# A change to a kernel

A Trainium2 kernel in Tile. Each change is traced through the code before it is run; then its result is given, and at the end why.

## The inputs

The reference program's inputs, by name, type and shape:

~~~text
x: float32 [32, 64, 256]
cond_1024: float32 [32, 256]
L0_cond_Wx: float32 [256, 1024]
L0_cond_Wh: float32 [256, 1024]
L0_cond_b: float32 [1024]
L0_ffn_k0: bool [512, 1024]
L0_ffn_k1: bool [1024, 1024]
L0_ffn_k2: bool [1024, 256]
L0_ffn_s0: float32 []
L0_ffn_s1: float32 []
L0_ffn_s2: float32 []
~~~

## The kernel

This version passes the check below.

~~~python
from collections import deque
from contextlib import ExitStack
import concourse.bass as bass
import concourse.tile as tile
from concourse import mybir
from concourse.bass import ts
from concourse._compat import with_exitstack
F32 = mybir.dt.float32
F32R = mybir.dt.float32r
U8 = mybir.dt.uint8
AF = mybir.ActivationFunctionType
ALU = mybir.AluOpType
PSUM = bass.MemoryType.PSUM
@with_exitstack
def lstm_ffn(ctx: ExitStack, tc: tile.TileContext, x, cond, wx_d, wh_d, b_d, k0_d, k1_d, k2_d, s0_d, s1_d, s2_d, out):
    nc = tc.nc
    P = 128
    N, T, D = x.shape
    H = cond.shape[1]
    G = 4 * H
    NQ = 4
    HQ = H // NQ
    F0 = k0_d.shape[1]
    F1 = k1_d.shape[1]
    FC0, FC1 = F0 // P, F1 // P
    SB = 16
    NB = T // SB
    TB = SB * N
    SH = 4
    AHEAD = 12
    X_STEPS = 21
    FIRST_CHORE = 2
    W2_STEP = 24
    WARM_UP = 8
    SUM_STEP = 28
    const = ctx.enter_context(tc.tile_pool(name="const", bufs=1))
    wpool = ctx.enter_context(tc.tile_pool(name="wx", bufs=1))
    xpool = ctx.enter_context(tc.tile_pool(name="x", bufs=4))
    gpool = ctx.enter_context(tc.tile_pool(name="xg", bufs=28))
    apool = ctx.enter_context(tc.tile_pool(name="act", bufs=24))
    hpool = ctx.enter_context(tc.tile_pool(name="hist", bufs=2))
    cell = ctx.enter_context(tc.tile_pool(name="cell", bufs=2))
    upool = ctx.enter_context(tc.tile_pool(name="bits", bufs=4))
    ps_g = ctx.enter_context(tc.tile_pool(name="ps_g", bufs=1, space=PSUM))
    ps_f = ctx.enter_context(tc.tile_pool(name="ps_f", bufs=4, space=PSUM))
    ps_o = ctx.enter_context(tc.tile_pool(name="ps_o", bufs=2, space=PSUM))
    ctx.enter_context(tc.manual_schedule())
    def act(shape, dtype, name):
        return apool.tile(shape, dtype, tag="act", name=name)
    xq = {}
    def load_x(i, half, engines, part=slice(0, SB // 2)):
        if part.start == 0:
            xq[i, half] = xpool.tile([P, SB // 2, HQ], F32, tag="x", name=f"x{i}_{half}")
        t0 = i * SB + half * (SB // 2)
        for q in range(NQ):
            engines[q % len(engines)].dma_start(
                out=xq[i, half][q * N : (q + 1) * N, part],
                in_=x[:, t0 + part.start : t0 + part.stop, ts(q, HQ)],
            )
    bias_tile = const.tile([P, 352], F32, name="bias")
    bias = bias_tile[:, : 4 * HQ].rearrange("p (g j) -> p g j", g=4)
    wh = const.tile([P, 2, G], F32, name="wh")
    wx = wpool.tile([P, 2, G], F32, tag="wx", name="wx")
    w0 = const.tile([P, 2, F0], F32R, name="w0")
    w1 = const.tile([P, FC0, F1], F32R, name="w1")
    w2 = const.tile([P, 2, FC1, P], F32R, name="w2")
    warm = const.tile([P, 40], F32, name="warm")
    nc.vector.memset(warm, 0.0)
    idle = const.tile([P, 512], mybir.dt.bfloat16, name="idle")
    nc.vector.memset(idle, 0.0)
    first = warm[:, 4 : 4 + N]
    nc.vector.memset(first[:1], 1.0)
    b_row = [act([P, 2, H], F32, f"b_row{i}") for i in range(2)]
    for t in b_row:
        nc.vector.memset(t, 0.0)
    def load_gates(t, w_d, pair, engines, chunks=slice(0, 2)):
        w_rows = w_d.rearrange("(p b) g -> p b g", b=2)
        cols = ts(pair, 2 * H)
        if len(engines) == 1:
            halves = [slice(0, P)]
        else:
            halves = [slice(0, P // 2), slice(P // 2, P)]
        for engine, half in zip(engines, halves):
            engine.dma_start(out=t[half, chunks, cols], in_=w_rows[half, chunks, cols])
    both = [nc.sync, nc.scalar]
    load_x(0, 0, both)
    for k in range(2):
        for pair, engine in enumerate(both):
            load_gates(wx, wx_d, pair, [engine], slice(k, k + 1))
    load_x(0, 1, both)
    for pair in range(2):
        load_gates(wh, wh_d, pair, both)
    nc.scalar.activation(warm[:, 1:2], warm[:, :1], AF.Sigmoid)
    h_first = const.tile([P, HQ], F32, name="h_first")
    nc.gpsimd.dma_start(out=h_first, in_=cond.rearrange("n (q j) -> q n j", q=NQ))
    b_rows = b_d.rearrange("(o g h) -> o g h", o=1, g=4)
    for i in range(2):
        nc.gpsimd.dma_start(out=b_row[i][:1], in_=b_rows[:, ts(i, 2)])
    scales = []
    for i, s_d in enumerate((s0_d, s1_d, s2_d)):
        s = const.tile([P, 1], F32, name=f"s{i}")
        nc.gpsimd.dma_start(out=s, in_=s_d.partition_broadcast(P))
        scales.append(s)
    load_x(1, 0, [nc.sync])
    load_x(1, 1, [nc.sync])
    k0_rows = k0_d.rearrange("(s p b) g -> s p b g", s=2, b=2)
    k0_bits = []
    for i in range(2):
        t = act([P, 2, F0], U8, f"k0_{i}")
        nc.sync.dma_start(out=t, in_=k0_rows[i])
        k0_bits.append(t)
    sgn2, nsgn2, nsgn = [], [], []
    for i, s in enumerate(scales[:2]):
        g2 = const.tile([P, 1], F32, name=f"sgn2_{i}")
        nc.gpsimd.tensor_scalar(g2, s, 0.0, 4.0, ALU.is_ge, ALU.mult)
        nc.gpsimd.tensor_scalar(g2, g2, -2.0, 0.0, ALU.add, ALU.add)
        gn2 = const.tile([P, 1], F32, name=f"nsgn2_{i}")
        nc.gpsimd.tensor_scalar(gn2, g2, -1.0, 0.0, ALU.mult, ALU.add)
        gn = const.tile([P, 1], F32, name=f"nsgn_{i}")
        nc.gpsimd.tensor_scalar(gn, g2, -0.5, 0.0, ALU.mult, ALU.add)
        sgn2.append(g2)
        nsgn2.append(gn2)
        nsgn.append(gn)
    total = const.tile([P, 1], F32, name="total")
    nc.gpsimd.tensor_tensor(total, scales[0], sgn2[0], ALU.mult)
    nc.gpsimd.tensor_tensor(total, total, scales[1], ALU.mult)
    nc.gpsimd.tensor_tensor(total, total, sgn2[1], ALU.mult)
    nc.gpsimd.tensor_tensor(total, total, scales[2], ALU.mult)
    minus1 = const.tile([P, 1], F32, name="minus1")
    nc.gpsimd.memset(minus1, -1.0)
    k1_rows = k1_d.rearrange("(k p) f -> k p f", p=P)
    k2_rows = k2_d.rearrange("(k p) f -> p k f", p=P)
    bits = {}
    def load_bits(i):
        if i >= FC0 + 2:
            return
        t = bits[i] = upool.tile([P, 1024], U8, tag="bits", name=f"bits{i}")
        if i < FC0:
            nc.sync.dma_start(out=t, in_=k1_rows[i])
        else:
            nc.sync.dma_start(out=t.rearrange("p (k f) -> p k f", k=4), in_=k2_rows[:, ts(i - FC0, 4), :])
    def make_w0(k, half):
        cols = ts(half, F0 // 2)
        tmp = act([P, F0 // 2], F32, f"w0t{k}{half}")
        nc.scalar.activation(tmp, k0_bits[0][:, k, cols], AF.Identity, scale=sgn2[0])
        return lambda: nc.vector.scalar_tensor_tensor(
            w0[:, k, cols], k0_bits[1][:, k, cols], nsgn2[0], tmp, ALU.mult, ALU.add
        )
    def make_w1(k):
        nc.scalar.activation(w1[:, k, :], bits[k], AF.Identity, bias=nsgn[1], scale=sgn2[1])
        load_bits(4 + k)
    def make_w2(k, m):
        nc.scalar.activation(
            w2[:, m, ts(k, 4)].rearrange("p k (q j) -> p k q j", q=NQ),
            bits[FC0 + k].rearrange("p (k q m j) -> p m k q j", k=4, q=NQ, m=2)[:, m],
            AF.Identity,
            bias=minus1,
            scale=2.0,
        )
    xT = {}
    def turn_x(i, half, part=slice(0, SB // 2)):
        if part.start == 0:
            xT[i, half] = act([P, SB // 2, 2, N], F32, f"xT{i}_{half}")
        nc.vector.transpose(
            xT[i, half][:, part], xq[i, half][:, part].rearrange("p t (j b) -> p t b j", b=2)
        )
    wx_q = wx.rearrange("p k (g q j) -> p k q g j", g=4, q=NQ)
    wh_q = wh.rearrange("p k (g q j) -> p k q g j", g=4, q=NQ)
    xg = {}
    load = [0]
    left_over = [2]
    turns = deque()
    def x_part(p, t, k, slots, start):
        i, s = divmod(t, SB // 2)
        for q in range(NQ):
            nc.tensor.matmul(
                p[q * N : (q + 1) * N, t % 2, slots],
                xT[i // 2, i % 2][:, s, k, :],
                wx_q[:, k, q, slots],
                start=start,
                stop=False,
                skip_group_check=True,
            )
    def x_bank(t):
        return ps_f.tile([P, 2, 4, HQ], F32, tag="pf", name=f"px{t}")
    def evict_x(p, t):
        xg[t] = gpool.tile([P, 2, 4 * HQ], F32, tag="xg", name=f"xg{t}")
        b = bias.rearrange("p g j -> p (g j)").unsqueeze(1).to_broadcast([P, 2, 4 * HQ])
        load[0] += 1
        nc.vector.tensor_tensor(xg[t], p.rearrange("p t g j -> p t (g j)"), b, ALU.add)
    def next_x(half):
        if half < 2 * NB:
            load[0] += 1
            turn_x(*divmod(half, 2))
            if half + 4 < 2 * NB:
                load_x(*divmod(half + 4, 2), [nc.sync])
    def x_products(t0, t1):
        for t in range(t0, t1, 2):
            p = x_bank(t)
            for s in range(2):
                for k in range(2):
                    start = s == 0 and k == 0
                    passes = min(left_over[0], 2)
                    if passes == 1:
                        x_part(p, t + s, k, slice(0, 2), start)
                        yield 1
                        x_part(p, t + s, k, slice(2, 4), False)
                    else:
                        x_part(p, t + s, k, slice(0, 4), start)
                    if s == 1 and k == 1:
                        evict_x(p, t)
                        half, left = divmod(t + 2, SB // 2)
                        if left == 2 and half + 1 < 2 * NB:
                            turns.append(half + 1)
                        if left == 6 and turns:
                            next_x(turns.popleft())
                    yield passes
    hist, hparts = {}, {}
    gate_banks = [ps_g.tile([P, TB], F32, tag=f"gates{i}", name=f"gates{i}") for i in range(2)]
    gates = [g[:, : 2 * HQ].rearrange("p (g j) -> p g j", j=HQ) for g in gate_banks]
    def gates_from_h(t, hT):
        for i, g in enumerate(gates):
            for k in range(2):
                for q in range(NQ):
                    nc.tensor.matmul(
                        g[q * N : (q + 1) * N],
                        hT[:, k, :],
                        wh_q[:, k, q, ts(i, 2)],
                        start=False,
                        stop=(k == 1),
                        skip_group_check=True,
                    )
    def gates_from_x(t):
        x_t = xg[t // 2 * 2][:, t % 2].rearrange("p (g j) -> p g j", g=4)
        for i, g in enumerate(gates):
            nc.scalar.copy(g, x_t[:, ts(i, 2)])
    def cell_step(t, c):
        sig = cell.tile([P, 3, HQ], F32, tag="sig", name=f"sig{t}")
        cand = cell.tile([P, HQ], F32, tag="cand", name=f"cand{t}")
        nc.scalar.activation(sig[:, 0:2, :], gates[0], AF.Sigmoid)
        nc.scalar.activation(cand, gates[1][:, 1], AF.Tanh)
        nc.scalar.activation(sig[:, 2, :], gates[1][:, 0], AF.Sigmoid)
        kept = cell.tile([P, HQ], F32, tag="kept", name=f"kept{t}")
        nc.vector.tensor_mul(kept, sig[:, 1, :], c)
        new = cell.tile([P, HQ], F32, tag="new", name=f"new{t}")
        nc.vector.tensor_mul(new, sig[:, 0, :], cand)
        c = cell.tile([P, HQ], F32, tag="c", name=f"c{t}")
        nc.vector.tensor_add(c, kept, new)
        th = cell.tile([P, HQ], F32, tag="th", name=f"th{t}")
        nc.scalar.activation(th, c, AF.Tanh)
        h = cell.tile([P, HQ], F32, tag="h", name=f"h{t}")
        nc.vector.tensor_mul(h, sig[:, 2, :], th)
        i, s = divmod(t, SH)
        if s == 0:
            hist[i] = hpool.tile([P, 2, SH * N], F32, tag="hist", name=f"hist{i}")
        hT = hist[i][:, :, ts(s, N)]
        nc.vector.transpose(hT, h.rearrange("p (j b) -> p b j", b=2))
        if t + 1 < T:
            gates_from_x(t + 1)
        return c, hT
    def split_h(i):
        b, s = divmod(i, SB // SH)
        if s == 0:
            hparts[b] = (
                hpool.tile([P, 2, TB], F32R, tag="hhi", name=f"hhi{b}"),
                hpool.tile([P, 2, TB], F32R, tag="hlo", name=f"hlo{b}"),
            )
        hi, lo = (p[:, :, ts(s, SH * N)] for p in hparts[b])
        full = hist.pop(i)
        nc.scalar.copy(hi, full)
        nc.vector.tensor_tensor(lo, full, hi, ALU.subtract)
    def evict(p, name):
        hi, lo = (act([P, TB], F32R, f"{name}{s}") for s in "hl")
        load[0] += 1
        nc.scalar.activation(hi, p, AF.Relu)
        nc.vector.scalar_tensor_tensor(lo, p, 0.0, hi, ALU.max, ALU.subtract)
        return hi, lo
    def output(b, po):
        for half in range(2):
            o = act([P, SB // 2, 2, 32], F32, f"o{b}_{half}")
            for m in range(2):
                turn_out(o, po[m][:, ts(half, TB // 2)], m)
                yield
            o = o.rearrange("p t m j -> p t (m j)")
            scale_out(o, xq[b, half])
            store(b, half, o, [nc.sync])
            yield
    def store(b, half, o, engines):
        t0 = b * SB + half * (SB // 2)
        for q in range(NQ):
            engines[q % len(engines)].dma_start(
                out=out[:, t0 : t0 + SB // 2, ts(q, HQ)], in_=o[q * N : (q + 1) * N]
            )
    def turn_out(o, p, m):
        nc.vector.transpose(o[:, :, m, :], p.rearrange("p (t n) -> p t n", n=N))
    def scale_out(o, res):
        nc.vector.scalar_tensor_tensor(o, o, total, res, ALU.mult, ALU.add)
    K2, F2, CB = FC0 // 2, F1 // 2, TB // 2
    sums = {}
    def make_sum(s, k):
        a11, a21 = w1[:, k, :F2], w1[:, k, F2:]
        a12, a22 = w1[:, K2 + k, :F2], w1[:, K2 + k, F2:]
        if s == 4:
            if k == 0:
                sums[s] = wpool.tile([P, K2, F2], F32R, tag="wx", name="s4")
            t = sums[s][:, k]
        else:
            t = gpool.tile([P, F2], F32R, tag="xg", name=f"s{s}_{k}")
        in0, in1, op = {
            1: (a21, a22, ALU.add),
            2: (sums.get((1, k)), a11, ALU.subtract),
            3: (a11, a21, ALU.subtract),
            4: (a12, sums.get((2, k)), ALU.subtract),
        }[s]
        nc.vector.tensor_tensor(t, in0, in1, op)
        sums[s, k] = t
    def parts(pool, tag, name):
        return [pool.tile([P, 2, CB], F32R, tag=tag, name=f"{name}{s}") for s in "hl"]
    def last_block(b):
        hi, lo = hparts.pop(b)
        full, b11, b2, t, a1 = [], {}, {}, {}, {}
        t2 = hpool.tile([P, K2, CB], F32, tag="hlo", name="t2")
        u = hpool.tile([P, 2, 2, CB], F32, tag="hhi", name="u")
        def quarter(i, k):
            return {1: full[k][:, 0], 2: t2[:, k], 3: full[k][:, 1], 4: full[K2 + k][:, 0]}[i]
        def differ(i, k):
            in0, in1 = {
                1: (full[k][:, 1], full[k][:, 0]),
                2: (full[K2 + k][:, 1], full[k][:, 0]),
                3: (full[K2 + k][:, 1], full[k][:, 1]),
                4: (full[K2 + k][:, 0], t2[:, k]),
            }[i]
            nc.vector.tensor_tensor(quarter(i, k), in0, in1, ALU.subtract)
        def split(i, k):
            if k % 2 == 0:
                t[i, k // 2] = parts(gpool, "xg", f"t{i}_{k}")
            h, l = (a[:, k % 2] for a in t[i, k // 2])
            nc.scalar.copy(h, quarter(i, k))
            nc.vector.tensor_tensor(l, quarter(i, k), h, ALU.subtract)
        def side(i):
            return lambda k, n: t[i, k // 2][n][:, k % 2]
        def product(bank, pair, a, b, first, last):
            for i in range(2):
                for k in range(K2):
                    for n in range(2):
                        nc.tensor.matmul(
                            bank[pair][:, i],
                            a(k)[:, ts(2 * pair + i, P)],
                            b(k, n),
                            start=first and i == 0 and k == 0 and n == 0,
                            stop=last and k == K2 - 1 and n == 1,
                            skip_group_check=True,
                        )
        def bank(name):
            return [ps_f.tile([P, 2, CB], F32, tag="pf", name=f"{name}{pair}") for pair in range(2)]
        def take(rows, half, pair, p):
            h, l = parts(apool, "act", f"c{rows}{half}_{pair}")
            nc.scalar.activation(h, p, AF.Relu)
            nc.vector.scalar_tensor_tensor(l, p, 0.0, h, ALU.max, ALU.subtract)
            for i in range(2):
                a1[rows * K2 + 2 * pair + i, half] = h[:, i], l[:, i]
        def take_sum(rows, half, pair, p, c):
            nc.vector.tensor_tensor(c, p, c, ALU.add)
            take(rows, half, pair, c)
        for m in range(FC0):
            p = ps_f.tile([P, TB], F32, tag="pf", name=f"p0_{b}_{m}")
            for n, (k, a) in enumerate(((0, hi), (0, lo), (1, hi), (1, lo))):
                nc.tensor.matmul(p, w0[:, k, ts(m, P)], a[:, k, :], start=(n == 0), stop=(n == 3))
            f = act([P, 2, CB], F32, f"f_{m}")
            full.append(f)
            nc.scalar.activation(f.rearrange("p c n -> p (c n)"), p, AF.Relu)
            if m < K2:
                if m % 2 == 0:
                    b11[m // 2] = parts(apool, "act", f"b11_{m}")
                h, l = (t[:, m % 2] for t in b11[m // 2])
                f = f[:, 0]
            else:
                b2[m - K2] = h, l = parts(apool, "act", f"b2_{m}")
            nc.scalar.copy(h, f)
            nc.vector.tensor_tensor(l, f, h, ALU.subtract)
            if m > K2:
                for i in (1, 2):
                    differ(i, m - K2 - 1)
            yield
        for half in range(2):
            load_x(b, half, [nc.sync])
        for i in (1, 2):
            differ(i, K2 - 1)
        x = bank("x")
        q = [g.rearrange("p (i n) -> p i n", i=2) for g in gate_banks]
        for pair in range(2):
            product(x, pair, lambda k: w1[:, k, :F2], lambda k, n: b11[k // 2][n][:, k % 2], True, False)
            nc.scalar.copy(q[pair], x[pair])
            for k in range(2):
                split(2, 2 * pair + k)
        for pair in range(2):
            product(x, pair, lambda k: w1[:, K2 + k, :F2], lambda k, n: b2[k][n][:, 0], False, True)
        for k in range(K2):
            split(1, k)
        for pair in range(2):
            take(0, 0, pair, x[pair])
        for pair in range(2):
            product(q, pair, lambda k: sums[2, k], side(2), False, False)
        nc.scalar.copy(u[:, 0], q[0])
        for i in (3, 4):
            for k in range(K2):
                differ(i, k)
            for k in range(K2):
                split(i, k)
            if i == 3:
                nc.scalar.copy(u[:, 1], q[1])
        v = [act([P, 2, CB], F32, f"v{pair}") for pair in range(2)]
        for pair in range(2):
            product(q, pair, lambda k: sums[1, k], side(1), False, False)
            nc.scalar.copy(v[pair], q[pair])
        r = bank("r")
        for pair in range(2):
            product(r, pair, lambda k: sums[3, k], side(3), True, False)
        for pair in range(2):
            take_sum(1, 1, pair, r[pair], v[pair])
        for pair in range(2):
            product(r, pair, lambda k: w1[:, K2 + k, F2:], side(4), False, True)
            take_sum(1, 0, pair, r[pair], u[:, pair])
        for pair in range(2):
            product(q, pair, lambda k: sums[4, k], lambda k, n: b2[k][n][:, 1], False, True)
            take(0, 1, pair, q[pair])
        po = [ps_o.tile([P, TB], F32, tag="po", name=f"po{b}_{m}") for m in range(2)]
        po_half = {
            (0, 0): po[0][:, :CB],
            (0, 1): po[0][:, CB:],
            (1, 0): po[1][:, :CB],
            (1, 1): ps_f.tile([P, TB], F32, tag="pf", name=f"po{b}_2")[:, :CB],
        }
        def layer2(half, m, ks, first, last):
            for k in ks:
                for n in range(2):
                    nc.tensor.matmul(
                        po_half[half, m],
                        w2[:, m, k],
                        a1[k, half][n],
                        start=first and k == ks[0] and n == 0 and (half, m) != (0, 1),
                        stop=last and k == ks[-1] and n == 1,
                        skip_group_check=True,
                    )
        os = [act([P, SB // 2, 2, 32], F32, f"o{b}_{half}") for half in range(2)]
        for ks in (range(K2), range(K2, FC0)):
            for m in range(2):
                layer2(0, m, ks, ks[0] == 0, ks[0] > 0)
        for m in range(2):
            turn_out(os[0], po_half[0, m], m)
        o = os[0].rearrange("p t m j -> p t (m j)")
        scale_out(o, xq[b, 0])
        store(b, 0, o, [nc.sync, nc.scalar])
        for m in range(2):
            layer2(1, m, [*range(K2, FC0), *range(K2)], True, True)
            turn_out(os[1], po_half[1, m], m)
            scale_out(os[1][:, :, m, :], xq[b, 1][:, :, ts(m, 32)])
        store(b, 1, os[1].rearrange("p t m j -> p t (m j)"), [nc.sync, nc.scalar])
    def ffn_block(b):
        hi, lo = hparts.pop(b)
        a0 = []
        for m in range(FC0):
            p = ps_f.tile([P, TB], F32, tag="pf", name=f"p0_{b}_{m}")
            for n, (k, a) in enumerate(((0, hi), (0, lo), (1, hi), (1, lo))):
                nc.tensor.matmul(p, w0[:, k, ts(m, P)], a[:, k, :], start=(n == 0), stop=(n == 3))
                if n < 3:
                    yield 1
            a0.append(evict(p, f"a0_{b}_{m}"))
            yield 1
        for half in range(2):
            load_x(b, half, [nc.sync])
        po = [ps_o.tile([P, TB], F32, tag="po", name=f"po{b}_{m}") for m in range(2)]
        a1 = {}
        def layer2(pairs):
            for m, k in pairs:
                for n in range(2):
                    nc.tensor.matmul(
                        po[m], w2[:, m, k], a1[k][n], start=(k == 0 and n == 0), stop=(k == FC1 - 1 and n == 1)
                    )
                    yield 1
        p1 = {}
        order = [(m, k) for ks in (range(0, 6), range(6, FC0)) for m in (0, 1) for k in ks]
        order += [(m, k) for m in range(2, FC1) for k in range(FC0)]
        for m, k in order:
            if k == 0:
                p1[m] = ps_f.tile([P, TB], F32, tag="pf", name=f"p1_{b}_{m}")
            for n in range(2):
                nc.tensor.matmul(
                    p1[m],
                    w1[:, k, ts(m, P)],
                    a0[k][n],
                    start=(k == 0 and n == 0),
                    stop=(k == FC0 - 1 and n == 1),
                )
                if not (k == FC0 - 1 and n == 1):
                    yield 1
            if k == FC0 - 1:
                a1[m] = evict(p1.pop(m), f"a1_{b}_{m}")
                yield 1
                if m >= 2 and m < FC1 - 1:
                    yield from layer2([(0, m - 2), (1, m - 2)])
        last = FC1 - 1
        yield from layer2([(0, last - 2), (0, last - 1), (1, last - 2)])
        yield from layer2([(0, last), (1, last - 1), (1, last)])
        outputs.append(output(b, po))
    outputs = deque()
    p_idle = ps_f.tile([P, TB], F32, tag="pf", name="p_idle")
    for g in gate_banks:
        nc.tensor.matmul(g, idle[:, :P], idle, start=True, stop=True)
    for n in range(WARM_UP):
        nc.tensor.matmul(p_idle, idle[:, :P], idle, start=True, stop=True)
    turn_x(0, 0, slice(0, SB // 4))
    turn_x(0, 0, slice(SB // 4, SB // 2))
    for i in range(4):
        load_bits(i)
    for half in range(2):
        load_x(2, half, [nc.sync])
    hT = const.tile([P, 2, N], F32, name="hT_first")
    c = cell.tile([P, HQ], F32, tag="c", name="c_first")
    nc.vector.memset(c, 0.0)
    def copy_bias():
        p_bias = ps_o.tile([P, 4, HQ], F32, tag="po", name="p_bias")
        for q in range(NQ):
            for i, t in enumerate(b_row):
                nc.tensor.matmul(
                    p_bias[q * N : (q + 1) * N, 2 * i : 2 * i + 2],
                    first,
                    t.rearrange("p g (q j) -> p q g j", q=NQ)[:, q],
                    start=(i == 0),
                    stop=True,
                    skip_group_check=True,
                )
        nc.vector.tensor_copy(bias, p_bias)
    banks = [x_bank(t) for t in range(0, SB // 2, 2)]
    for slots in (slice(0, 2), slice(2, 4)):
        for t in range(SB // 2):
            x_part(banks[t // 2], t, 0, slots, t % 2 == 0 and slots.start == 0)
    copy_bias()
    for t in range(SB // 2):
        x_part(banks[t // 2], t, 1, slice(0, 4), False)
        if t % 2:
            evict_x(banks[t // 2], t - 1)
            if t == 1:
                turn_x(0, 1)
    nc.vector.transpose(hT, h_first.rearrange("p (j b) -> p b j", b=2))
    for _ in x_products(SB // 2, AHEAD):
        pass
    gates_from_x(0)
    def ffn():
        for b in range(NB - 1):
            yield from ffn_block(b)
        yield from last_block(NB - 1)
    chores = deque()
    chores += [lambda k=k, h=h: make_w0(k, h) for k in range(2) for h in range(2)]
    chores += [lambda k=k: make_w1(k) for k in range(FC0)]
    chores2 = deque(lambda k=k, m=m: make_w2(k, m) for k in range(2) for m in range(2))
    sum_parts = deque(lambda s=s, k=k: make_sum(s, k) for k in range(K2) for s in range(1, 5))
    splits, w0_parts = deque(), deque()
    work = x_products(AHEAD, T)
    total_x = (T - AHEAD) * 4
    total_ffn = (NB - 1) * (4 * FC0 + 2 * FC0 * FC1 + 4 * FC1)
    done = 0
    for t in range(T):
        load[0] = 0
        gates_from_h(t, hT)
        c, hT = cell_step(t, c)
        if t % SH == SH - 1:
            splits.append(t // SH)
        if outputs:
            load[0] += 1
            if next(outputs[0], "end") == "end":
                outputs.popleft()
        if t == X_STEPS:
            work, done = ffn(), 0
        goal = (t + 1) * total_x // X_STEPS if t < X_STEPS else (t + 1 - X_STEPS) * total_ffn // (T - X_STEPS)
        while done < goal:
            left_over[0] = goal - done
            done += next(work)
        if t == X_STEPS - 1:
            next(work, None)
        if turns and load[0] < 2:
            next_x(turns.popleft())
        if splits and (load[0] < 2 or t >= X_STEPS or t == SH * splits[0] + 2 * SH - 1):
            split_h(splits.popleft())
        else:
            if t >= FIRST_CHORE and chores:
                part = chores.popleft()()
                if part is not None:
                    w0_parts.append(part)
            elif t >= W2_STEP and chores2:
                chores2.popleft()()
            if w0_parts and (load[0] < 2 or t == X_STEPS - 1):
                w0_parts.popleft()()
            if sum_parts and t >= SUM_STEP and load[0] < 2:
                sum_parts.popleft()()
    assert not sum_parts
    for _ in work:
        if outputs and next(outputs[0], "end") == "end":
            outputs.popleft()
_INS = [
    "x", "cond_1024", "L0_cond_Wx", "L0_cond_Wh", "L0_cond_b",
    "L0_ffn_k0", "L0_ffn_k1", "L0_ffn_k2", "L0_ffn_s0", "L0_ffn_s1", "L0_ffn_s2",
]
def kernel(**inputs):
    import numpy as _np
    import concourse.bacc as _bacc
    import concourse.tile as _tile
    from concourse import mybir as _mybir
    from concourse.bass_utils import run_bass_kernel_spmd as _run
    nc = _bacc.Bacc("TRN2", target_bir_lowering=False, num_devices=1)
    arrays, args = {}, []
    for name in _INS:
        a = _np.ascontiguousarray(inputs[name])
        arrays[f"in_{name}_dram"] = a
        args.append(nc.dram_tensor(f"in_{name}_dram", a.shape, _mybir.dt.from_np(a.dtype), kind="ExternalInput").ap())
    x = inputs["x"]
    args.append(nc.dram_tensor("out_dram", x.shape, _mybir.dt.float32, kind="ExternalOutput").ap())
    with _tile.TileContext(nc) as tc:
        lstm_ffn(tc, *args)
    r = _run(nc, [arrays], core_ids=[0])
    return r.results[0]["out_dram"]
~~~

## The check

Each version is built for the chip and then run in the instruction-level simulator with its race detector on. The run must end, and the outputs must be finite and agree with the reference within bounds. A version can fail by a data race, a semaphore race, a deadlock, NaN or inf, wrong values, a read of memory that it has not written, or a refusal by the build. The simulator fills memory that was never written with NaN and refuses most reads of bytes that still belong to an earlier tile. Tile gives a tile its slot at its first write; tiles of one tag take their slots in the order in which the code first writes them, while other ready work may be reordered; a deadlock over slots is found when the kernel is built.

## Change 1, to the kernel above

~~~diff
--- before.py
+++ after.py
@@ -28,10 +28,15 @@
     TB = SB * N
     SH = 4
     AHEAD = 12
-    X_STEPS = 21
-    FIRST_CHORE = 2
+    X_STEPS = 20
+    FIRST_QUARTERS = 5
+    QUARTERS = [
+        [(5, 1), (5, 7)], [(5, 2), (5, 6)], [(5, 5), (6, 1)], [(5, 3), (5, 4)], [(6, 7), (6, 6)], [(6, 2), (6, 5)],
+        [(7, 1), (6, 3)], [(6, 4), (7, 7)], [(7, 6), (7, 2)], [(7, 5)], [(7, 3), (7, 4)],
+    ]
+    FIRST_CHORE = 1
     W2_STEP = 24
-    WARM_UP = 8
+    WARM_UP = 6
     SUM_STEP = 28
     const = ctx.enter_context(tc.tile_pool(name="const", bufs=1))
     wpool = ctx.enter_context(tc.tile_pool(name="wx", bufs=1))
@@ -192,6 +197,8 @@
         if half < 2 * NB:
             load[0] += 1
             turn_x(*divmod(half, 2))
+            if half >= FIRST_QUARTERS:
+                differences.extend((half, ns) for ns in ((1, 3), (2, 4)))
             if half + 4 < 2 * NB:
                 load_x(*divmod(half + 4, 2), [nc.sync])
     def x_products(t0, t1):
@@ -210,11 +217,92 @@
                     if s == 1 and k == 1:
                         evict_x(p, t)
                         half, left = divmod(t + 2, SB // 2)
-                        if left == 2 and half + 1 < 2 * NB:
+                        if left == 2 and half + 1 < FIRST_QUARTERS:
                             turns.append(half + 1)
                         if left == 6 and turns:
                             next_x(turns.popleft())
                     yield passes
+    wx_sum, x_sum, xq_banks, xg_quarter, uv = {}, {}, {}, {}, {}
+    differences = deque()
+    def sum_wx():
+        a11, a12 = wx[:, 0, : 2 * H], wx[:, 1, : 2 * H]
+        a21, a22 = wx[:, 0, 2 * H :], wx[:, 1, 2 * H :]
+        for i in (1, 2, 3, 4):
+            t = wx_sum[i] = act([P, 2 * H], F32, f"sx{i}")
+            in0, in1, op = {
+                1: (a21, a22, ALU.add),
+                2: (wx_sum[1], a11, ALU.subtract),
+                3: (a11, a21, ALU.subtract),
+                4: (a12, wx_sum.get(2), ALU.subtract),
+            }[i]
+            nc.gpsimd.tensor_tensor(t, in0, in1, op)
+    def x_quarter(i, k, half):
+        return xT[i // 2, i % 2][:, ts(half, SB // 4), k]
+    def differ_x(i, ns):
+        if i not in x_sum:
+            x_sum[i] = act([P, 4, SB // 4, N], F32, f"tx{i}")
+        t = x_sum[i]
+        b11, b12, b21, b22 = (x_quarter(i, k, half) for k in range(2) for half in range(2))
+        load[0] += 1
+        for n in ns:
+            in0, in1 = {1: (b12, b11), 2: (b22, t[:, 0]), 3: (b22, b12), 4: (b21, t[:, 1])}[n]
+            nc.vector.tensor_tensor(t[:, n - 1], in0, in1, ALU.subtract)
+    def quarter_bank(pool, tag, name):
+        return pool.tile([P, SB // 4, 2, HQ], F32, tag=tag, name=name)
+    def bias_of(pair):
+        b = bias[:, ts(pair, 2)].rearrange("p g j -> p (g j)")
+        return b.unsqueeze(1).to_broadcast([P, SB // 4, 2 * HQ])
+    def flat(p):
+        return p.rearrange("p t g j -> p t (g j)")
+    def take_x(i, pair, half, p, other):
+        t = xg_quarter[i, pair, half] = gpool.tile([P, SB // 4, 2, HQ], F32, tag="xg", name=f"xq{i}_{pair}{half}")
+        load[0] += 1
+        nc.vector.tensor_tensor(flat(t), flat(p), other, ALU.add)
+    def x_products_of(i, n):
+        banks = xq_banks.setdefault(i, {})
+        pair_of = {1: 0, 2: 0, 3: None, 4: 1, 5: None, 6: None, 7: None}
+        x, q, r = (banks.get(s) for s in "xqr")
+        if n == 1:
+            x = banks["x"] = quarter_bank(ps_f, "pf", f"qx{i}")
+            turns.append(i + 1)
+        if n == 7:
+            r = banks["r"] = quarter_bank(ps_f, "pf", f"qr{i}")
+            nc.scalar.copy(flat(r), bias_of(1))
+        weights = {
+            1: (wx[:, 0], 0), 2: (wx[:, 1], 0), 4: (wx[:, 1], 2 * H),
+            3: (wx_sum[4], 0), 5: (wx_sum[1], 0), 6: (wx_sum[2], 0), 7: (wx_sum[3], 0),
+        }[n]
+        w = weights[0][:, weights[1] : weights[1] + 2 * H].rearrange("p (g q j) -> p q g j", g=2, q=NQ)
+        if n in (1, 2, 3):
+            b = {1: (0, 0), 2: (1, 0), 3: (1, 1)}[n]
+            b = x_quarter(i, *b)
+        else:
+            b = x_sum[i][:, {5: 0, 6: 1, 7: 2, 4: 3}[n]]
+        p = {1: x, 2: x, 7: r, 4: r}.get(n, q)
+        for s in range(SB // 4):
+            for k in range(NQ):
+                nc.tensor.matmul(
+                    p[k * N : (k + 1) * N, s],
+                    b[:, s],
+                    w[:, k],
+                    start=(n == 1 and s == 0),
+                    stop=(n in (2, 3, 4)),
+                    skip_group_check=True,
+                )
+        if n == 1:
+            q = banks["q"] = quarter_bank(ps_o, "po", f"qq{i}")
+            nc.scalar.copy(q, x)
+        elif n == 2:
+            take_x(i, 0, 0, x, bias_of(0))
+        elif n in (6, 5):
+            t = uv[i, n] = act([P, SB // 4, 2, HQ], F32, f"uv{i}_{n}")
+            nc.scalar.copy(t, q)
+            if n == 5:
+                take_x(i, 1, 1, r, flat(t))
+        elif n == 3:
+            take_x(i, 0, 1, q, bias_of(0))
+        elif n == 4:
+            take_x(i, 1, 0, r, flat(uv[i, 6]))
     hist, hparts = {}, {}
     gate_banks = [ps_g.tile([P, TB], F32, tag=f"gates{i}", name=f"gates{i}") for i in range(2)]
     gates = [g[:, : 2 * HQ].rearrange("p (g j) -> p g j", j=HQ) for g in gate_banks]
@@ -231,9 +319,13 @@
                         skip_group_check=True,
                     )
     def gates_from_x(t):
-        x_t = xg[t // 2 * 2][:, t % 2].rearrange("p (g j) -> p g j", g=4)
+        half, s = divmod(t, SB // 2)
         for i, g in enumerate(gates):
-            nc.scalar.copy(g, x_t[:, ts(i, 2)])
+            if half < FIRST_QUARTERS:
+                x_t = xg[t // 2 * 2][:, t % 2].rearrange("p (g j) -> p g j", g=4)[:, ts(i, 2)]
+            else:
+                x_t = xg_quarter[half, i, s // (SB // 4)][:, s % (SB // 4)]
+            nc.scalar.copy(g, x_t)
     def cell_step(t, c):
         sig = cell.tile([P, 3, HQ], F32, tag="sig", name=f"sig{t}")
         cand = cell.tile([P, HQ], F32, tag="cand", name=f"cand{t}")
@@ -507,6 +599,9 @@
     p_idle = ps_f.tile([P, TB], F32, tag="pf", name="p_idle")
     for g in gate_banks:
         nc.tensor.matmul(g, idle[:, :P], idle, start=True, stop=True)
+    zeros = [ps_o.tile([P, TB], F32, tag="po", name=f"zeros{i}") for i in range(2)]
+    for z in zeros:
+        nc.tensor.matmul(z, idle[:, :P], idle, start=True, stop=True)
     for n in range(WARM_UP):
         nc.tensor.matmul(p_idle, idle[:, :P], idle, start=True, stop=True)
     turn_x(0, 0, slice(0, SB // 4))
@@ -519,14 +614,14 @@
     c = cell.tile([P, HQ], F32, tag="c", name="c_first")
     nc.vector.memset(c, 0.0)
     def copy_bias():
-        p_bias = ps_o.tile([P, 4, HQ], F32, tag="po", name="p_bias")
+        p_bias = zeros[0][:, : 4 * HQ].rearrange("p (g j) -> p g j", g=4)
         for q in range(NQ):
             for i, t in enumerate(b_row):
                 nc.tensor.matmul(
                     p_bias[q * N : (q + 1) * N, 2 * i : 2 * i + 2],
                     first,
                     t.rearrange("p g (q j) -> p q g j", q=NQ)[:, q],
-                    start=(i == 0),
+                    start=False,
                     stop=True,
                     skip_group_check=True,
                 )
@@ -536,6 +631,7 @@
         for t in range(SB // 2):
             x_part(banks[t // 2], t, 0, slots, t % 2 == 0 and slots.start == 0)
     copy_bias()
+    sum_wx()
     for t in range(SB // 2):
         x_part(banks[t // 2], t, 1, slice(0, 4), False)
         if t % 2:
@@ -556,8 +652,9 @@
     chores2 = deque(lambda k=k, m=m: make_w2(k, m) for k in range(2) for m in range(2))
     sum_parts = deque(lambda s=s, k=k: make_sum(s, k) for k in range(K2) for s in range(1, 5))
     splits, w0_parts = deque(), deque()
-    work = x_products(AHEAD, T)
-    total_x = (T - AHEAD) * 4
+    t_quarters = FIRST_QUARTERS * SB // 2
+    work = x_products(AHEAD, t_quarters)
+    total_x = (t_quarters - AHEAD) * 4 + sum(4 * len(row) for row in QUARTERS)
     total_ffn = (NB - 1) * (4 * FC0 + 2 * FC0 * FC1 + 4 * FC1)
     done = 0
     for t in range(T):
@@ -573,11 +670,23 @@
         if t == X_STEPS:
             work, done = ffn(), 0
         goal = (t + 1) * total_x // X_STEPS if t < X_STEPS else (t + 1 - X_STEPS) * total_ffn // (T - X_STEPS)
+        if t == X_STEPS - len(QUARTERS) - 2:
+            turns.append(FIRST_QUARTERS)
+        if X_STEPS - len(QUARTERS) <= t < X_STEPS:
+            for i, n in QUARTERS[t - X_STEPS + len(QUARTERS)]:
+                while turns and turns[0] <= i:
+                    next_x(turns.popleft())
+                while differences and differences[0][0] <= i and n > 2:
+                    differ_x(*differences.popleft())
+                x_products_of(i, n)
+                done += 4
         while done < goal:
             left_over[0] = goal - done
             done += next(work)
         if t == X_STEPS - 1:
             next(work, None)
+        if differences and load[0] < 2:
+            differ_x(*differences.popleft())
         if turns and load[0] < 2:
             next_x(turns.popleft())
         if splits and (load[0] < 2 or t >= X_STEPS or t == SH * splits[0] + 2 * SH - 1):
~~~

### Trace

1. The hunks, in order.
 - Constants: `X_STEPS` 21 to 20, `FIRST_CHORE` 2 to 1, `WARM_UP` 8 to 6, and new `FIRST_QUARTERS` and `QUARTERS`.
 - `next_x`: fills `differences` for halves 5 and up.
 - `x_products`: appends a turn only below half 5.
 - New block: `sum_wx` (4 `act` tiles, GpSimd), `differ_x` (`act`), `x_products_of` (banks in `pf` and `po`, `uv` in `act`, results in `xg`).
 - `gates_from_x`: reads `xg_quarter` from half 5 on.
 - `zeros`: two `po` banks. `p_bias` becomes a view of `zeros[0]` with `start=False`.
 - Call of `sum_wx()`, new `total_x`, and new work in the step loop.

2. Sizes. `NQ * N` = 128 gives N = 32; halves 5 to 7 give NB = 4 and T = 64. H = 256, HQ = 64, TB = 512, FC0 = FC1 = 8. The new `act` and `xg` tiles hold 512 fp32 each, 2 KiB, as the old ones do, so no pool grows.

3. Is the seven-product algebra right? Let a11, a12 be wx k = 0, 1 for gates 0-1, and a21, a22 those for gates 2-3. Differences are T1 = b12-b11, T2 = b22-T1, T3 = b22-b12, T4 = b21-T2. Bank x holds P1 then P1+P2. Bank q holds P1, +P6 (saved as `uv[i, 6]`), +P5 (saved as `uv[i, 5]`), +P3. Bank r holds bias+P7, read with `uv[i, 5]`, then +P4, read with `uv[i, 6]`. The reversed sign of T4 matches the plus. Per half, `QUARTERS` gives 1, 7, then 6 and 2 in either order, 5, 3, 4. Every read follows its product. The values close.

4. Do the `start=False` products over ScalarE-written banks add? ScalarE writes do not change the written-bits, by the Trainium skill's PSUM page, so earlier matmuls must leave them set. Each `zeros` matmul covers 512 columns on 128 partitions, and `p_bias` no longer clears anything, so both `po` slots stay set. In `pf`, a finished `px` or `qx` bank has all 512 columns written after its one clear per quadrant. `qr` and `qq` therefore accumulate. `p_bias` adds onto zeros. This closes.

5. Can `pf` slots block? First writes run qx5, qr5, px34, qx6, qr6, px36, qx7, qr7, px38. In strict rotation over 4, qr6 takes qx5's slot (done at step 10), px36 takes qr5's (step 12), qx7 takes px34's (step 13), qr7 takes qx6's (step 14) and px38 takes qr6's (step 16). Each predecessor is finished earlier in the code. In `po`, qq7 at step 15 follows `(5, 3)` at step 12. No cycle.

6. Does the pass count fit? `total_x` = 28*4 + 21*4 = 196, so the goal is floor(9.8(t+1)). At t = 8 `done` is 88. The last 24 passes of `x_products` fall in steps 9 to 19 and end exactly at 196. No `StopIteration`.

7. The Vector budget `load[0]` also gates `w0_parts`, and the new code adds to it in `differ_x` and `take_x`. Are all four w0 parts issued before `ffn()` begins at t = 20? The gate is `if w0_parts and (load[0] < 2 or t == X_STEPS - 1)`, one pop per step, reached only in the `else` of the split branch. Steps 0 to 8:
 - t=0: evicts pair 12 and turns half 2. No chore.
 - t=1: goal 19, evicts pair 14, load 1. `make_w0(0,0)` is appended and popped.
 - t=2: evicts pair 16, which appends 3; `next_x(3)` makes load 2. `make_w0(0,1)` is appended, not popped.
 - t=3: load 1, split 0 takes the branch.
 - t=4: goal 49, evicts pairs 20 and 22, load 2. `make_w0(1,0)` is appended.
 - t=5: evicts pair 24, turns half 4, load 2. `make_w0(1,1)` is appended.
 - t=6: goal 68, evicts pair 26, load 1. Part (0,1) is popped.
 - t=7: 5 is appended to `turns` (20-11-2 = 7); pair 28 has left 6, so `next_x(5)` runs, load 2. No pop.
 - t=8: evicts pairs 30 and 32, load 2. No pop.
 Parts (1,0) and (1,1) remain.

8. Steps 9 to 19:
 - t=9: `(5, 7)` forces two `differ_x`, load 2.
 - t=10: take of `(5, 2)`, then `next_x(6)`, load 2.
 - t=11: take plus one `differ_x`; split 1 is forced (4*1+7 = 11).
 - t=12: two takes, load 2.
 - t=13: one `differ_x` plus eviction of pair 34, load 2.
 - t=14: two takes, load 2. The last `make_w1` is issued here.
 - t=15: split 2 is forced.
 - t=16: one take and two `differ_x`, load 3.
 - t=17: take plus eviction of pair 36, load 2; `next_x(8)` does nothing.
 - t=18: the row is `[(7, 5)]`, load 1, but split 3 is pending and takes the branch.
 - t=19: load 3. Split 4 is pending but not forced (it would be at 23), so the `else` runs and `t == X_STEPS - 1` pops one part, (1,0).
 Part (1,1) is left in the deque. Its ScalarE half went only to the temporary; the returned lambda is the only writer of `w0[:, 1, 512:1024]`.

9. Is it popped before its first read? At t = 20 the goal is 576//44 = 13 passes, covering m = 0 to 2 and one pass of m = 3, all below column 512. Evictions give load 3, and split 4 takes the branch at `t >= X_STEPS`. At t = 21 the goal is 26. Passes 19 and 20 are m = 4, k = 1: `w0[:, k, ts(m, P)]` is columns 512 to 639 of k = 1. This runs before that step's `else`, where load is 3 anyway (evictions of m = 3, 4, 5). The read therefore precedes the write in the code, and dependencies follow code order, so nothing makes the matmul wait for the later write.

10. What do those bytes hold? `w0` is its own tile in `const` with one buffer. The only writer of this region is the deferred lambda, so its bytes were never written. The simulator's fill there is NaN, which the matmul into `p0_0_4` would take in.

11. Remaining places. `xg`: 32 tiles as before, and the first sums at t = 28 take released slots. `s4` reuses `wx` at t >= 28, after the quarter reads end at 19. `sum_wx` runs on GpSimd with SBUF operands only. Both `differ_x` calls for a half precede its products with n > 2. Split 3, at t = 18, precedes `ffn()`. These close.

12. Weighing. The algebra, written-bits and slots hold. The certain fault is `w0[:, 1, 512:]`, read at step 21 before its part leaves `w0_parts`; it depends on Python counts alone, so it occurs on every schedule. NaN on the way is its consequence, so the nearest name is a read of memory never written, with E as the close alternative.

Verdict before the run: it reads memory that it has not written, or goes out of bounds (chance of passing: 4 in 100).

### Result

The version read memory that it had not written, or went out of bounds.

~~~text
RuntimeError: Attempt to read data for sbuf tensor w0_93 (id: 9) accessed memory that's uninitialized
~~~

## Trying a fix

Steps 8 to 10 found it: the message's `w0_93` is `w0`, read at `w0[:, 1, 512:]` while its part still waits in `w0_parts`. A repair can empty that deque before `ffn()` starts; the `t == X_STEPS` branch does so whatever `load[0]` or a split decides.

~~~diff
--- before.py
+++ after.py
@@ -669,4 +669,6 @@
                 outputs.popleft()
         if t == X_STEPS:
+            while w0_parts:
+                w0_parts.popleft()()
             work, done = ffn(), 0
         goal = (t + 1) * total_x // X_STEPS if t < X_STEPS else (t + 1 - X_STEPS) * total_ffn // (T - X_STEPS)
~~~

All four `make_w0` calls are made by step 5, so at step 20 the deque holds every part not yet popped, and the loop writes it before the first `next(work)` of `ffn()`. No tile is added, and the last temporary and `k0_bits[1]` are released sooner. The first w2 read falls at step 26, after its parts at 24 and 25. What remains is a value fault that the early stop hid in the seven-product code. Chance of passing: 87 in 100.

The patched version passed the check.

The run confirms that draining `w0_parts` before `ffn()` removes the unwritten read, and that nothing else stopped the check; it was not run on a chip. This cures the fault and keeps the whole change. Only part (1,1) is left for the loop, which adds one Vector write to step 20 outside the `load[0]` budget. Popping outside the split's `else`, with a loop at `X_STEPS - 1`, is another place.

## Why change 1 failed

The rule comes from the code and the check: the write of each `w0` part must stand before its first read in code order, since a later write adds no wait to that read. Nothing in the old kernel enforced this. Its single pop per step sufficed because its step loop had only evictions, turns and splits, which left further light steps with no split pending, such as step 14. On a chip the matmul would use whatever those bytes held (not run).

The trace in hindsight. The forecast was right. Steps 7 to 9 decided it: the load count for each step, the one pop at t = 19, and the read at passes 19 and 20 of `ffn()`. Recounted goals (9, 19, 29, 39, 49, 58, 68, 78, 88) and the 13 and 26 FFN passes agree. The message settles that the unwritten read stops the run before any NaN is reported. It does not name the part; (1,1) follows from the count. The patched version keeps every line that steps 3 to 6 examined and passed, which bears out their verdict on algebra, written-bits and slots.

To carry over. When a change adds to a budget counter that also gates deferred writes, count the pops step by step, including the last-chance one, and compare them with the number of deferred writes before the first read.
